# A change to a kernel

A Trainium2 kernel in raw Bass. Each change is traced through the code before it is run; then its result is given, and at the end why.

## The inputs

From the reference program:

~~~python
kernel_name = 'mk_gnn_resnorm_d1_gnn_r8_35aaa1'
_drawn_inputs = setup_inputs
def setup_inputs(seed: int=0):
    np.random.seed(seed)
    _w = jnp.asarray
    def _rec_inputs():
        import jax
        import jax.numpy as jnp
        _gk = jax.random.key(seed)
        x = -0.0005121 + 1.001 * jax.random.normal(jax.random.fold_in(_gk, 1), (6250, 64), jnp.float32)
        src = jax.random.randint(jax.random.fold_in(_gk, 2), (200000,), 0, 6250, jnp.int32)
        dst = jax.random.randint(jax.random.fold_in(_gk, 3), (200000,), 0, 6250, jnp.int32)
        _o = jnp.argsort(dst, stable=True)
        src = src[_o]
        dst = dst[_o]
        edge_attr_64 = -9.77346e-05 + 0.999888 * jax.random.normal(jax.random.fold_in(_gk, 12), (200000, 64), jnp.float32)
        return (x, src, dst, edge_attr_64)
    x, src, dst, edge_attr_64 = _rec_inputs()
    def _L0_gnn_setup():
        import jax, jax.numpy as jnp
        import numpy as np
        N_NODES = 6250
        N_EDGES = 100000
        D_EDGE = 64
        D_NODE = 64
        D_IN = 2 * D_EDGE + D_NODE
        D_HID = 256
        D_OUT = 64
        key = jax.random.key(seed)
        ks = jax.random.split(key, 6)
        node_feat = jax.random.normal(ks[0], (N_NODES, D_NODE), dtype=jnp.float32)
        edge_feat = jax.random.normal(ks[1], (N_EDGES, D_EDGE), dtype=jnp.float32)
        senders = jax.random.randint(ks[2], (N_EDGES,), 0, N_NODES, dtype=jnp.int32)
        receivers = jax.random.randint(ks[3], (N_EDGES,), 0, N_NODES, dtype=jnp.int32)
        W1 = jax.random.normal(ks[4], (D_IN, D_HID), dtype=jnp.float32) * (1.0 / np.sqrt(D_IN))
        b1 = jnp.zeros((D_HID,), dtype=jnp.float32)
        W2 = jax.random.normal(ks[5], (D_HID, D_OUT), dtype=jnp.float32) * (1.0 / np.sqrt(D_HID))
        b2 = jnp.zeros((D_OUT,), dtype=jnp.float32)
        return {'node_feat': node_feat, 'edge_feat': edge_feat, 'senders': senders, 'receivers': receivers, 'W1': W1, 'b1': b1, 'W2': W2, 'b2': b2}
    _L0_gnn_all = _L0_gnn_setup()
    _L0_gnn_in = {k: v for k, v in _L0_gnn_all.items() if k in ('W1', 'b1', 'W2', 'b2')}
    del _L0_gnn_all
    return {'x': x, 'src': src, 'dst': dst, 'edge_attr_64': edge_attr_64, 'L0_gnn_W1': _L0_gnn_in['W1'], 'L0_gnn_b1': _L0_gnn_in['b1'], 'L0_gnn_W2': _L0_gnn_in['W2'], 'L0_gnn_b2': _L0_gnn_in['b2']}
def setup_inputs(seed=0):
    import zlib
    import numpy as np
    out = dict(_drawn_inputs(seed))
    spreads = {'L0_gnn_b1': (0.0, 0.355), 'L0_gnn_b2': (0.0, 0.281)}
    factors = {}
    for name, (base, spread) in spreads.items():
        noise = np.random.default_rng([zlib.crc32(name.encode()), seed]).standard_normal(out[name].shape)
        drawn = base * np.exp(spread * noise) if base else spread * noise
        out[name] = jnp.asarray(drawn.astype(out[name].dtype))
    for name, factor in factors.items():
        out[name] = (out[name] * factor).astype(out[name].dtype)
    return out
~~~

## The kernel

This version passes the check below. Parts that the changes do not touch are left out, as marked.

~~~python
from contextlib import ExitStack
import concourse.bass as bass
from concourse import mybir
from concourse.alu_op_type import AluOpType as ALU
N_NODES = 6250
N_EDGES = 200000
D = 64
D_HID = 256
P = 128
EPS = 1e-05
COLS = 16
QUAD = 4
QUADS = COLS // QUAD
CHUNK = P * COLS
# ... lines 15 to 17 left out
HALF = COLS // HALVES
# ... lines 19 to 32 left out
GT = 4
assert NT % (2 * GT) == 0
FIRST = 2
MINIS = 3
# ... lines 37 to 41 left out
SLOT_GROUPS = -(-N_NODES // GROUP_NODES)
NODE_PAIRS = SLOT_GROUPS // 2
# ... lines 44 to 50 left out
ALL_TILES = NODE_PAIRS * TILES
# ... lines 52 to 59 left out
SLOT_W = 3 * D + 2
# ... lines 61 to 73 left out
assert NODE_PAIRS % 2 == 1 and SLOT_GROUPS * GROUP_NODES <= TABLE_ROWS
# ... lines 75 to 77 left out
def build(nc, x, src, dst, edges, w1, b1, w2, b2, consts, out):
# ... lines 79 to 86 left out
    slot_tab = nc.dram_tensor("slot_tiles", (NODE_PAIRS, P, TILES * SLOT_W), bf16, kind="Internal").ap()
    in_tab = nc.dram_tensor("in_table", (TABLE_ROWS, D), fp32, kind="Internal").ap()
    with ExitStack() as ctx:
        def sb(name, shape, dt=fp32):
            return ctx.enter_context(nc.sbuf_tensor(name, shape, dt))
        def ps(name, shape):
            return ctx.enter_context(nc.psum_tensor(name, shape, fp32))
        def sem(name):
            return ctx.enter_context(nc.semaphore(name))
        cst = sb("cst", [P, 3 * P + 4 + SLOT_COLS + NODE_PAIRS + SLOT_GROUPS])
        ident = cst[:, 0:P]
# ... lines 98 to 103 left out
        pair_first = cst[:, 3 * P + 3 + SLOT_COLS:3 * P + 3 + SLOT_COLS + NODE_PAIRS]
        group_slot = cst[:, 3 * P + 3 + SLOT_COLS + NODE_PAIRS:3 * P + 3 + SLOT_COLS + NODE_PAIRS + SLOT_GROUPS]
        minus_limit = cst[:, 3 * P + 3 + SLOT_COLS + NODE_PAIRS + SLOT_GROUPS:]
        iota_h = sb("iota_h", [P, SLOT_COLS], fp16)
        above_bf = sb("above_bf", [P, P], bf16)
        nothing = sb("nothing", [P, 6 * D], bf16)
# ... lines 110 to 130 left out
        flag_i = sb("flag_i", [P, 1], i32)
        feat = [sb(f"feat{b}", [P, COLS, D]) for b in range(2)]
        rest = sb("rest", [P, COLS, D])
        parts_flat = [sb(f"parts{b}", [P, COLS * (1 + SLOT_W)], bf16) for b in range(2)]
        parts = [flat[:, :].rearrange("p (c w) -> p c w", c=COLS) for flat in parts_flat]
        same = [sb(f"same{b}", [P, QUAD, P], bf16) for b in range(2)]
        hot_flat = [sb(f"onehot{b}", [P, COLS * WINDOW], bf16) for b in range(2)]
        onehot = [flat[:, :].rearrange("p (a n w) -> p a n w", n=WINDOW, w=2) for flat in hot_flat]
        iota_twice = sb("iota_twice", [P, WINDOW, 2], bf16)
        payload = [sb(f"payload{b}", [P, COLS, D]) for b in range(2)]
        again_sign = [sb(f"again_sign{b}", [P, COLS]) for b in range(2)]
# ... lines 142 to 148 stand in the diff
        b2s = sb("b2s", [P, 1])
        stats = sb("stats", [P, GT, 6])
        mv = sb("mv", [P, GT, 2])
        var_eps = sb("var_eps", [P, GT])
        minus_half = sb("minus_half", [P, GT])
        in_now = sb("in_now", [P, D])
        rstd = sb("rstd", [P, GT])
        with ExitStack() as early:
            def sb_early(name, shape, dt=fp32):
                return early.enter_context(nc.sbuf_tensor(name, shape, dt))
            rows_i1 = sb_early("rows_i1", [N_CHUNKS, CHUNK], i32)
# ... lines 160 to 176 left out
        with ExitStack() as middle:
            def sb_middle(name, shape, dt=fp32):
                return middle.enter_context(nc.sbuf_tensor(name, shape, dt))
            with ExitStack() as sharing:
                to_slot = [sharing.enter_context(nc.sbuf_tensor(f"to_slot{m}", [P, MINI, SLOT_COLS], bf16)) for m in range(MINIS)]
                slots_out = [sharing.enter_context(nc.sbuf_tensor(f"slots_out{b}", [P, NODE_PAIRS, MINIS, SLOT_W], bf16))
                             for b in range(2)]
            to_node = sb_middle("to_node", [P, OH_BUFS, HOT], bf16)
            apart = sb_middle("apart", [P, APARTS, HOT], bf16)
            slot_rel = [sb_middle(f"slot_rel{r}", [P, PART_TILES]) for r in range(RING)]
            halves_sum = [sb_middle(f"halves_sum{k}", [P, HOT]) for k in range(4)]
            used = (OH_BUFS + APARTS) * HOT // 2 + RING * PART_TILES + 4 * HOT
            sb_middle("end_sharing", [P, MINIS * MINI * SLOT_COLS // 2 + NODE_PAIRS * MINIS * SLOT_W - used])
# ... lines 190 to 199 stand in the diff
        sb("room", [P, CHUNK + 2 * MINI * TILES + (3 * MINI * RANKS + MINI * BATCH_TILES + 2 * RANKS) // 2
                    + max(3 * CHUNK, (MINI + 1) * RANKS // 2)])
        psum = ps("psum", [P, 8, 512])
        bank = [psum[:, n, :] for n in range(8)]
        ps_nodes = bank[0]
        ps_pay = bank[1]
        ps_win = [[bank[2 + b][D * h:D * (h + 1), 0:WINDOW] for h in range(HALVES)] for b in range(2)]
        ps_share = bank[4:8]
        ps_y = bank[2:4]
        ps_back = bank[6:8]
        ps_fold = [bank[n][D:2 * D, 0:HOT] for n in (3, 2)]
        all_ranks = psum[:, 4:8, :].rearrange("p a k -> p (a k)")[:, 0:RANKS]
        s_cst = sem("s_cst")
        s_row = [sem(f"s_row{n}") for n in range(2)]
        s_w = sem("s_w")
        s_x = sem("s_x")
        s_xz = sem("s_xz")
        s_share_f = sem("s_share_f")
        RANK_PIECES = [(a, min(512, RANKS - a)) for a in range(0, RANKS, 512)]
        ps_totals = bank[2][0:BATCH_TILES, 0:2 * BATCHES_OF_RANKS * SLOT_GROUPS]
        ps_over = bank[2][:, 2 * BATCHES_OF_RANKS * SLOT_GROUPS:2 * BATCHES_OF_RANKS * SLOT_GROUPS + 2]
        s_first = sem("s_first")
        s_totals = sem("s_totals")
        s_one = sem("s_one")
# ... lines 224 to 260 left out
        s_slot_rel = sem("s_slot_rel")
        s_to_node = sem("s_to_node")
        s_tile = sem("s_tile")
        s_to_node_act = sem("s_to_node_act")
        s_apart = sem("s_apart")
        s_flush = sem("s_flush")
        s_fold = sem("s_fold")
        s_folded = sem("s_folded")
        s_reload = sem("s_reload")
        s_ina = sem("s_ina")
        s_agg = sem("s_agg")
# ... lines 272 to 280 stand in the diff
        s_y = sem("s_y")
        s_half = sem("s_half")
        s_yT = sem("s_yT")
        s_yTs = sem("s_yTs")
        s_st = sem("s_st")
        s_ag = sem("s_ag")
        s_mv = sem("s_mv")
        s_rs = sem("s_rs")
        s_ln = sem("s_ln")
        s_out = sem("s_out")
        PRE_WIDE = 6
# ... lines 292 to 298 left out
        class Mode:
            def __init__(self, n, cols=COLS, window=False, share=False, sums=False, only=0):
                self.n, self.cols, self.window, self.share, self.sums, self.only = n, cols, window, share, sums, only
                self.quads = [(QUAD * q, min(QUAD, cols - QUAD * q)) for q in range(-(-cols // QUAD))]
# ... lines 303 to 340 left out
        def sums_before(mode, u):
            for g in range(NODE_PAIRS - 1):
# ... lines 343 to 346 left out
        ROUNDS = -(-NODE_PAIRS // 2)
# ... lines 348 to 371 left out
        def tiles_of(t, g, lead=0):
            if isinstance(g, int) and g == GROUPS:
                return t[lead + NT * P:lead + (NT + 1) * P, :]
            return t[bass.ds(g * (GT * P) + lead, GT * P), :].rearrange("(p t) d -> p (t d)", t=GT)
        def tiles_in(g):
            return 1 if isinstance(g, int) and g == GROUPS else GT
        def tile_cols(t, g, n):
            return t[:, bass.ds(g * GT, n), :]
        def all_groups(e, group):
            for g in range(GROUPS + 1):
                group(g, g % 2)
        @block.sync
        def _(e):
# ... lines 385 to 392 left out
            def load_chunk(d, b, pads=1):
                at, parts_of = d * CHUNK, (P, P)
# ... lines 395 to 397 left out
                for h, n in enumerate(parts_of):
                    e.dma_start(feat[b][0:n, h * HALF:(h + 1) * HALF, :],
                                edges[bass.ds(at + h * HALF_EDGES, n * HALF), :].rearrange(
# ... lines 401 to 406 left out
            def step(c, i, b, mode, at):
                if not (isinstance(c, int) and c + 2 >= N_CHUNKS):
                    e.wait_ge(s_rest, c + 3)
                    load_chunk(c + 2, b)
                if mode.share:
                    e.wait_ge(s_slot_ev, CHUNK_ROUNDS * (at + 1) + BANKS)
                    e.dma_start(slot_tab[:, :, bass.ds(at * (MINIS * SLOT_W), MINIS * SLOT_W)].rearrange("g p w -> p g w"),
                                slots_out[b][:, :, :, :].rearrange("p g m w -> p g (m w)")).then_inc(s_slot_out[b], 16)
                if mode is SUMMING:
                    for k in range(RING, PARTS * NODE_PAIRS):
                        if SUM_FROM[at] < first_tile(k - RING + 1) <= SUM_FROM[at + 1]:
                            e.wait_ge(s_tile, first_tile(k - RING + 1) + OH_BUFS)
                            load_part(k // PARTS, k % PARTS)
            for b in range(2):
# ... lines 421 to 428 stand in the diff
            with nc.allow_non_contiguous_dma(reason="64 biases, twice"):
                for h in range(2):
                    e.dma_start(b2s[D * h:D * (h + 1), :], b2.rearrange("(n a) -> n a", a=1)).then_inc(s_w, 16)
            def first_pieces(i):
                assert PART_FROM[RING] <= MINIS * 2 * (SHARE_PAIRS // 2)
                if i == 0:
                    for b in range(2):
                        e.wait_ge(s_slot_out[b], 16 * (SHARE_PAIRS // 2 + 1))
                for k in (2 * i, 2 * i + 1):
                    p, z = divmod(k, PIECES)
                    lo, hi = PART_FROM[p:p + 2]
# ... lines 440 to 446 left out
            e.dma_start(xs[:, 0:NT, :].rearrange("p (g t) d -> p g (t d)", t=GT),
                        x[0:NT * P, :].rearrange("(g p t) d -> p g (t d)", p=P, t=GT)).then_inc(s_x, 16)
            e.dma_start(xs[0:REST, NT, :], x[NT * P:, :]).then_inc(s_x, 16)
            summing_loop(e, step)
            def load_table(g, b, k, s):
                n = tiles_in(g)
                e.dma_start(tabs[b][:, k, 0:n * D], tiles_of(out_tab, g, k * TABLE_ROWS)).then_inc(s, 16)
# ... lines 454 to 485 left out
            def group(g, b):
                if g + 2 <= GROUPS:
                    e.wait_ge(s_sum, g + 1)
# ... lines 489 to 491 left out
        def _(e):
            e.sem_inc(s_free, 1)
            e.memset(aggT[:, :], 0.0).then_inc(s_wadd, 1)
# ... lines 495 to 502 left out
            def add_chunk(c, i, b, mode, at):
                e.wait_ge(s_tgt, c + 1)
                for t in range(mode.cols):
                    if t % QUAD == 0:
                        e.wait_ge(s_ev, quad_no(c, mode) + t // QUAD + 3)
                    at = bass.IndirectOffsetOnAxis(ap=target[b][:, t:t + 1], axis=0)
                    if mode.window:
# ... lines 510 to 513 left out
                        e.indirect_dma_start(out_tab, at, payload[b][:, t, :], None,
                                             element_offset=k * TABLE_ROWS * D, compute_op=ALU.add).then_inc(s_tab[k], 16)
                    else:
                        e.wait_ge(s_in, 16 * (COLS * (c - N_CHUNKS) + t + 1))
                        e.nop(nofuse=True)
                        e.indirect_dma_start(in_tab if mode is BY_DST else out_tab, at, payload[b][:, t, :], None,
                                             compute_op=ALU.add).then_inc(s_in, 16)
                    if t == QUAD - 1:
                        e.sem_inc(s_free, 1)
            def add_pair(i, mode, at):
                for b in range(2):
                    add_chunk(2 * i + b, i, b, mode, at)
# ... lines 526 to 542 left out
            def group(g, b):
                e.wait_ge(s_ag, g + 1)
                e.tensor_tensor(rstd[:, 0:tiles_in(g)], var_eps[:, 0:tiles_in(g)], minus_half[:, 0:tiles_in(g)],
                                ALU.pow).then_inc(s_rs, 1)
                e.wait_ge(s_ln, g + 1)
                if g == GROUPS:
                    e.dma_start(out[NT * P:N_NODES, :], xs[0:REST, NT, :]).then_inc(s_out, 16)
                else:
                    e.dma_start(tiles_of(out, g), tile_cols(xs, g, GT).rearrange("p r d -> p (r d)")).then_inc(s_out, 16)
            all_groups(e, group)
            e.wait_ge(s_out, 16 * (GROUPS + 1))
        @block.scalar
        def _(e):
# ... lines 556 to 558 left out
            def code_rows(n, q):
                code, own = quad_rows(n, q)
                e.activation(code, own, ACT.Copy, bias=float(CODE)).then_inc(s_rows_code[n], 1)
            for n in range(2):
                e.wait_ge(s_row[n], 64)
                e.activation(rows_f[n][:, :], rows_i[n][:, :], ACT.Copy).then_inc(s_f[n], 1)
                if n == 0:
                    code_rows(0, 0)
            for w, (n, a, z) in enumerate(TBATCH):
                e.wait_ge(s_tp, w + 1)
                e.activation(cols_f[n][:, :, a:z].rearrange("p c j -> p j c"),
                             bank[w % 4][:, 0:(z - a) * N_CHUNKS].rearrange("p (j c) -> p j c", c=N_CHUNKS),
                             ACT.Copy).then_inc(s_te, 1)
            def split_hi(i, c, b):
                e.wait_ge(s_feat[b], 32 * (i + 1))
                e.wait_ge(s_quad, QUADS * c + 1)
                e.activation(parts[b][:, :, 1:1 + D], feat[b][:, :, :], ACT.Copy).then_inc(s_hi, 1)
            def put_nodes(s, b):
                e.activation(parts[b][:, SHARE_FROM:COLS, 1 + 3 * D:1 + SLOT_W],
                             share_nodes[:, bass.ds(s, 1), :, :].rearrange("p a k w -> p (a k) w"),
                             ACT.Copy).then_inc(s_nodes_in, 1)
            def split_mid(c, b):
                e.wait_ge(s_rest, c + 3)
                e.activation(parts[b][:, :, 1 + D:1 + 2 * D], rest[:, :, :], ACT.Copy).then_inc(s_mid, 1)
            def slots(i, s, b, rounds):
                for r in rounds:
# ... lines 585 to 588 left out
                    n = min(2, NODE_PAIRS - g)
                    e.activation(slots_out[b][:, g:g + n, m, :],
                                 ps_share[r % BANKS][:, 0:n * SLOT_W].rearrange("p (g w) -> p g w", w=SLOT_W),
                                 ACT.Copy).then_inc(s_slot_ev, 1)
            def chunk(c, i, b, mode, at, ahead=True):
                ahead = ahead and not is_final(c)
                before = sums_before(mode, at)
                if ahead and not mode.share:
                    split_hi(i + b, c + 1, 1 - b)
                for q in range(QUADS):
                    if q < len(mode.quads):
# ... lines 600 to 604 left out
                        e.activation(payload[b][:, t:t + n, :], quad[:, :, 1:D + 1], ACT.Copy)
                        e.activation(again_sign[b][:, t:t + n], quad[:, :, 0], ACT.Sign, bias=minus_limit,
                                     scale=unweight).then_inc(s_ev, 1)
                    if mode.sums:
                        tiles_to_nodes(at, q)
# ... lines 610 to 613 left out
                    if mode.share:
                        if q == 0:
                            split_hi(i + b, c + 1, 1 - b)
                            put_nodes(at + 1, 1 - b)
                        rounds = range(MINIS * q, MINIS * q + MINIS)
                        slots(i, at, b, rounds[:MID_AFTER])
                        if q == 1:
                            split_mid(c + 1, 1 - b)
                        slots(i, at, b, rounds[MID_AFTER:])
            def to_far(g, i):
# ... lines 624 to 628 left out
                e.activation(apart[:, n % APARTS, :], iota_h[:, 0:HOT], ACT.Abs, bias=slot_rel[p % RING][:, k:k + 1],
                             scale=-1.0).then_inc(s_apart, 1)
            def from_far(g, i):
# ... lines 632 to 634 left out
                e.activation(to_node[:, node_buf(g, i), :], apart[:, n % APARTS, :], ACT.Relu, bias=1.0,
                             scale=-1.0).then_inc(s_to_node_act, 1)
            def tiles_to_nodes(u, q):
# ... lines 638 to 642 left out
                for part in range(len(ends) + 1):
# ... lines 644 to 646 left out
                    for k in range(0, len(mine), APARTS):
                        for at in mine[k:k + APARTS]:
                            to_far(*at)
                        for at in mine[k:k + APARTS]:
                            from_far(*at)
            def flush(g):
# ... lines 653 to 656 left out
                for k in range(4):
                    last = e.activation(halves_sum[k][:, :], ps_share[k][:, 0:HOT], ACT.Copy)
                    if k % 2:
                        last.then_inc(s_flush, 1)
            def put_sums(g, h, c):
                e.wait_ge(s_fold, 2 * g + (h + 2))
                e.activation(aggT[D:2 * D, bass.ds(g * PAIR_NODES + GROUP_NODES * h, GROUP_NODES)], ps_fold[c % 2],
                             ACT.Copy).then_inc(s_folded, 1)
# ... lines 665 to 670 left out
            e.activation(share_f[:, :, :].rearrange("p k (c m) -> p k c m", m=MINIS),
                         cols_f[0][:, FIRST:END_SHARE, SHARE_FROM:COLS].rearrange("p c (m k) -> p k c m", m=MINIS),
                         ACT.Copy).then_inc(s_share_f, 1)
# ... lines 674 to 677 left out
            for n in range(BATCHES_OF_RANKS):
                for j, (a, w) in enumerate(RANK_PIECES):
                    e.wait_ge(s_ranks, len(RANK_PIECES) * n + j + 1)
                    e.activation(first_slot[:, :, :].rearrange("p g t -> p (g t)")[:, a:a + w], all_ranks[:, a:a + w],
                                 ACT.Copy).then_inc(s_first, 1)
# ... lines 683 to 686 left out
            flush(NODE_PAIRS - 1)
            e.wait_ge(s_pre, PRE_FLAG)
            again = e.value_load(flag_i[0:1, 0:1], min_val=0, max_val=1)
            with e.If(again > 0):
                prologue(PAIRS)
                with e.Fori(PAIRS, 2 * PAIRS - 1) as i:
                    for b in range(2):
                        chunk(2 * i + b, i, b, BY_DST, None)
                for b in range(2):
                    chunk(4 * PAIRS - 2 + b, 2 * PAIRS - 1, b, BY_DST, None, b == 0)
                prologue(2 * PAIRS)
                with e.Fori(2 * PAIRS, 2 * PAIRS + SHARE_PAIRS - 1) as i:
                    for b in range(2):
                        chunk(2 * i + b, i, b, SHARE_BY_SRC, None)
# ... lines 701 to 711 stand in the diff
                    e.wait_ge(s_o, g - 1)
                for m in range(2):
                    e.wait_ge(s_h, 2 * g + m + 1)
                    e.activation(hid[b][:, m, 0:n * P].rearrange("h (t p) -> h t p", t=n),
                                 bank[4 + m][:, 0:n * P].rearrange("h (p t) -> h t p", t=n), ACT.Relu,
                                 bias=b1s[:, m:m + 1]).then_inc(s_relu, 1)
            def biased(g, b):
                rows, cols = (P, 2 * P) if g < GROUPS else (D, P)
                e.wait_ge(s_o, g + 1)
                if g >= 2:
                    e.wait_ge(s_yT, g - 1)
                e.activation(yT[b][0:rows, 0:cols], ps_y[b][0:rows, 0:cols],
                             ACT.Identity, bias=b2s[0:rows, :]).then_inc(s_yTs, 1)
            def group(g, b):
# ... lines 726 to 740 stand in the diff
            steps = [0]
            def step(ins):
                steps[0] += 1
                ins.then_inc(s_pre, 1)
                e.wait_ge(s_pre, steps[0])
            e.memset(zeros[:, :, :], 0.0).then_inc(s_zero, 1)
            e.memset(ones[:, :], 1.0).then_inc(s_one, 1)
            e.memset(minus_half[:, :], -0.5)
            step(e.memset(win_at[:, :, :], 0))
            for s, first in ((s_wadd, 1), (s_rest, 2), (s_quad, QUADS + 1),
                             (s_tile, OH_BUFS), (s_slot, CHUNK_ROUNDS), (s_slot_ev, BANKS), (s_flush, 2), (s_fold, 1), (s_folded, 1), (s_to_node_act, 1),
# ... lines 752 to 754 left out
            e.tensor_copy(ident_bf[:, :], ident).then_inc(s_one, 1)
# ... lines 756 to 758 left out
            e.tensor_tensor(fold_mat[:, :], ident[:, 0:D], ident[:, D:2 * D], ALU.add)
# ... lines 760 to 767 left out
            e.tensor_scalar(spare_row[:, :], part_no, float(SPARE), None, ALU.add).then_inc(s_one, 1)
            def code_rows(q):
                code, own = quad_rows(0, q)
                e.tensor_scalar(code, own, CODE, None, ALU.add).then_inc(s_rows_rest, 1)
# ... lines 772 to 779 left out
            for h in range(HALVES):
                last = e.tensor_scalar(diag[:, h, :], ident[0:N_CHUNKS, 0:N_CHUNKS], lowest[:, h:h + 1], None, ALU.mult)
# ... lines 782 to 785 left out
            step(e.tensor_scalar(cols_code[0][:, :, :], cols_f[0][:, :, :], float(CODE), None, ALU.add))
            e.wait_ge(s_b, 1)
            lows = HALVES * N_CHUNKS
            step(e.tensor_copy(base[:, :, :].rearrange("p h c -> p (h c)"), bank[7][:, 0:lows]))
            step(e.tensor_copy(win_at[:, 1:, :].rearrange("p c h -> p h c"),
                               bank[7][0:1, 0:lows].rearrange("p (h c) -> p h c", h=HALVES)))
            step(e.tensor_reduce(is_wide[:, :], bank[7][:, lows:lows + HALVES], AX.X, ALU.max))
# ... lines 793 to 795 left out
            for h in range(HALVES):
                cols = slice(HALF * h, HALF * (h + 1))
                last = e.scalar_tensor_tensor(rel[:, :, cols], cols_f[1][:, :, cols], shift[:, 0:1],
                                              base[:, h, :].rearrange("p (c k) -> p c k", k=1).to_broadcast(
                                                  [P, N_CHUNKS, HALF]), ALU.add, ALU.subtract)
# ... lines 801 to 822 left out
            def nodes_of(n):
# ... lines 824 to 827 left out
                high, both = (v[:, :, :].rearrange("p k (c m) -> p k c m", m=MINIS) for v in (node_hi_i, node_i))
                for k in range(MINI // 2 * n, MINI // 2 * (n + 1)):
                    e.tensor_copy(by_chunk[:, k, :, :, 0], high[:, k, :, :])
                    last = e.tensor_tensor(by_chunk[:, k, :, :, 1], both[:, k, :, :], high[:, k, :, :], ALU.subtract)
                step(last)
            def ranks():
                for n in range(BATCHES_OF_RANKS):
# ... lines 835 to 837 left out
                    for k in range(MINI - 1):
                        step(e.tensor_tensor(before[:, k + 1, :, :], before[:, k, :, :], in_group[:, k, :, :], ALU.add))
                    if n > 0:
                        e.wait_ge(s_totals, n)
                    step(e.tensor_tensor(counts[:, :, :], before[:, MINI - 1, :, :], in_group[:, MINI - 1, :, :], ALU.add))
# ... lines 843 to 852 left out
                    step(e.tensor_tensor(place[:, :, :, :].rearrange("p k g t -> p k (g t)"),
                                         before[:, :, :, :].rearrange("p k g t -> p k (g t)"),
                                         first_slot[:, :, :].rearrange("p (a g) t -> p a (g t)", a=1).to_broadcast(
                                             [P, MINI, RANKS]), ALU.add))
                    step(e.tensor_tensor(place[:, :, :, :], place[:, :, :, :], in_group[:, :, :, :], ALU.mult))
                    step(e.tensor_tensor(half_sum, place[:, :, 0:7, :], place[:, :, 7:14, :], ALU.add))
                    step(e.tensor_tensor(quarter_sum, half_sum[:, :, 0:3, :], half_sum[:, :, 3:6, :], ALU.add))
                    e.tensor_tensor(eighth_sum[:, :, 0, :], quarter_sum[:, :, 0, :], quarter_sum[:, :, 1, :], ALU.add)
                    step(e.tensor_tensor(eighth_sum[:, :, 1, :], quarter_sum[:, :, 2, :], half_sum[:, :, 6, :], ALU.add))
                    by_chunk = slot[:, BATCH_CHUNKS * n:BATCH_CHUNKS * (n + 1), :].rearrange("p c (m k) -> p k c m", m=MINIS)
                    eighths = [eighth_sum[:, :, h, :].rearrange("p k (c m) -> p k c m", m=MINIS) for h in range(2)]
                    for k in range(MINI):
                        last = e.tensor_tensor(by_chunk[:, k, :, :], eighths[0][:, k, :, :], eighths[1][:, k, :, :], ALU.add)
                    step(last)
            def flags():
# ... lines 868 to 873 left out
                step(e.tensor_scalar(pair_first, pair_first, shift[:, 0:1], None, ALU.add))
            def split_rest(c, b):
# ... lines 876 to 878 left out
                e.tensor_tensor(rest[:, :, :], feat[b][:, :, :], parts[b][:, :, 1:1 + D],
                                ALU.subtract).then_inc(s_rest, 1)
            def split_lo(c, b):
                e.wait_ge(s_mid, c + 1)
                e.tensor_tensor(parts[b][:, :, 1 + 2 * D:1 + 3 * D], rest[:, :, :],
# ... lines 884 to 889 left out
            def add_window(c, b, ats, h):
# ... lines 891 to 893 left out
                at = ats[h]
                e.tensor_tensor(aggT[0:D, bass.ds(at, WINDOW)], aggT[0:D, bass.ds(at, WINDOW)],
                                ps_win[1 - b][h], ALU.add).then_inc(s_wadd, 1)
# ... lines 897 to 913 left out
            def relative(g, p):
# ... lines 915 to 917 left out
                e.scalar_tensor_tensor(slot_rel[p % RING][:, 0:n], slots_in[p % RING][:, 0:n, 3 * D],
                                       pair_first[:, bass.ds(g, 1)], slots_in[p % RING][:, 0:n, 3 * D + 1],
                                       ALU.subtract, ALU.add).then_inc(s_slot_rel, 1)
            def tiles_to_nodes(tiles):
                for g, i in (divmod(n, TILES) for n in tiles):
# ... lines 923 to 927 left out
                    if i == PART_FROM[p]:
                        if p + 1 < PARTS:
                            relative(g, p + 1)
                        elif g + 1 < NODE_PAIRS:
# ... lines 932 to 939 left out
            def targets(c, b, d, mode):
                e.wait_ge(s_ev, quad_no(c, mode) + len(mode.quads) + 2)
                e.wait_ge(s_free, c + 1)
                n = mode.cols
# ... lines 944 to 1008 left out
            def chunk(c, i, b, mode, at, d=None, ahead=True):
                if mode.share:
                    sharing_chunk(c, i, b, mode, at)
                    return
                d = c if d is None else d
                if mode.sums:
                    summing_chunk(c, i, b, mode, at)
# ... lines 1016 to 1042 left out
            e.memset(xs[96:P, NT, :], 0.0).then_inc(s_xz, 1)
# ... lines 1044 to 1051 left out
            with e.If(again > 0):
                e.tensor_scalar(cols_code[1][:, :, :], cols_f[1][:, :, :], float(CODE), None, ALU.add).then_inc(s_codes, 1)
# ... lines 1054 to 1067 left out
                    chunk(c, 0, b, SHARE_BY_SRC, None, c - (2 * N_CHUNKS - FIRST), b == 0)
                e.wait_ge(s_wadd, HALVES * (N_CHUNKS + 1) + 2)
                with e.Fori(0, N_TILES) as i:
                    e.wait_ge(s_inT, i + 1)
                    cols = aggT[0:D, bass.ds(i * P, P)]
                    e.scalar_tensor_tensor(cols, bank[0][0:D, 0:P], is_wide[0:D, 0:1], cols, ALU.mult, ALU.add).then_inc(s_ina, 1)
                e.wait_ge(s_ina, N_TILES + 1)
                e.wait_ge(s_reload, 16 * OUT_TABLES * 2)
            e.wait_ge(s_wadd, HALVES * (N_CHUNKS + 1) + 2)
            e.sem_inc(s_in_ready, 1)
            def sum_tables(g, b):
                n = tiles_in(g)
# ... lines 1080 to 1089 stand in the diff
                if g >= 2:
                    e.wait_ge(s_ln, g - 1)
                if g < GROUPS:
                    back = ps_back[b][:, 0:2 * P].rearrange("p (t h d) -> p h t d", h=2, d=D)
                    mine, own = (v.rearrange("p (h t) d -> p h t d", h=2) for v in (y[b], tile_cols(xs, g, n)))
                    e.tensor_tensor(mine, own, back, ALU.add).then_inc(s_y, 1)
                else:
                    e.tensor_tensor(y[b][:, 0:1, :], tile_cols(xs, g, n),
                                    ps_back[b][:, 0:D].rearrange("p (t d) -> p t d", d=D), ALU.add).then_inc(s_y, 1)
                e.wait_ge(s_y, g + 1)
                for t in range(n):
                    last = e.bn_stats(stats[:, t, :], y[b][:, t, :])
                last.then_inc(s_st, 1)
                e.wait_ge(s_st, g + 1)
                for t in range(n):
                    last = e.bn_aggr(mv[:, t, :], stats[:, t, :])
# ... lines 1106 to 1124 stand in the diff
            for w, (n, a, z) in enumerate(TBATCH):
                if w == 0:
                    e.wait_ge(s_cst, 16)
                if a == 0:
                    e.wait_ge(s_f[n], 1)
                if w >= 4:
                    e.wait_ge(s_te, w - 3)
                for j in range(a, z):
                    last = e.transpose(bank[w % 4][:, (j - a) * N_CHUNKS:(j - a + 1) * N_CHUNKS],
                                       rows_f[n][:, j // HALF * HALF_EDGES + j % HALF:(j // HALF + 1) * HALF_EDGES:HALF], ident[0:N_CHUNKS, 0:N_CHUNKS])
                last.then_inc(s_tp, 1)
# ... lines 1136 to 1138 left out
            e.matmul(bank[7][:, 0:lows], ones[0:N_CHUNKS, :], diag[:, :, :].rearrange("p h c -> p (h c)"), start=True, stop=True)
            e.matmul(bank[7][:, lows:lows + HALVES], ones[0:N_CHUNKS, :], wide[:, :], start=True, stop=True).then_inc(s_b, 1)
            e.wait_ge(s_te, 2 * BATCHES)
            e.wait_ge(s_pre, PRE_EARLY)
            def ranks():
                flat = counts[:, :, :].rearrange("p g t -> p (g t)")
                first_slots = slot_row[:, :, :].rearrange("p g t -> p (g t)")
                for n in range(BATCHES_OF_RANKS):
                    e.wait_ge(s_pre, PRE_GROUPS[n])
                    e.wait_ge(s_first, len(RANK_PIECES) * n)
                    for j, (a, w) in enumerate(RANK_PIECES):
                        e.matmul(bank[4 + j][:, 0:w], above_bf[:, :], flat[:, a:a + w], start=True, stop=False)
                        e.matmul(bank[4 + j][:, 0:w], ones_bf[0:1, :], first_slots[:, a:a + w], start=False,
# ... lines 1152 to 1174 left out
            def slot_round(s, b, r):
# ... lines 1176 to 1181 left out
                for g in range(first, min(first + 2, NODE_PAIRS)):
# ... lines 1183 to 1187 left out
            def sum_tiles(g, i):
# ... lines 1189 to 1192 left out
                both = (i, i + 1)
                for j in both:
# ... lines 1195 to 1199 left out
                def product(j, k, h, bank_no, cols, begin, end):
                    p, rows = part_of(j), halves[h]
                    return e.matmul(ps_share[bank_no + h][cols, 0:HOT],
                                    slots_in[p % RING][rows, j - PART_FROM[p], D * k:D * (k + 1)],
                                    to_node[rows, node_buf(g, j), :], start=begin, stop=end)
                for j in both:
# ... lines 1206 to 1210 left out
                for j in both:
                    cols = slice(D * (j % 2), D * (j % 2 + 1))
                    for h in range(2):
                        last = product(j, 2, h, 2, cols, j < 2, j >= TILES - 2)
                last.then_inc(s_tile, 2)
            def fold(g, h, c):
# ... lines 1217 to 1219 left out
                e.wait_ge(s_folded, 2 * g + (h + 1))
                e.matmul(ps_fold[c % 2], fold_mat[:, :], halves_sum[h][:, :], start=True, stop=False)
                e.matmul(ps_fold[c % 2], fold_mat[:, :], halves_sum[2 + h][:, :], start=False, stop=True).then_inc(s_fold, 1)
            def chunk(c, i, b, mode, at, d=None):
                d = c if d is None else d
                before = sums_before(mode, at)
# ... lines 1226 to 1228 left out
                for q in range(QUADS):
# ... lines 1230 to 1250 left out
                    if mode.share:
                        for r in range(MINIS * q, MINIS * q + MINIS):
                            slot_round(at, b, r)
                    if mode.window:
                        if q == QUADS - 1:
                            if mode.sums and sums_before(mode, at - 1) is not None:
                                e.wait_ge(s_folded, 2 * sums_before(mode, at - 1) + 3)
                            sum_windows(c, b)
                        if mode.sums:
                            for n in unit_tiles(at, q)[::2]:
# ... lines 1261 to 1263 left out
            e.matmul(bank[3][:, 0:WINDOW], nothing[:, 0:P], nothing[:, 0:WINDOW], start=True, stop=True)
# ... lines 1265 to 1272 left out
            with e.If(again > 0):
                e.wait_ge(s_codes, 1)
                e.wait_ge(s_rows_code[1], QUADS)
                with e.Fori(PAIRS, 2 * PAIRS) as i:
                    for b in range(2):
                        chunk(2 * i + b, i, b, BY_DST, None, 2 * i + b - N_CHUNKS)
                with e.Fori(2 * PAIRS, 2 * PAIRS + SHARE_PAIRS) as i:
                    for b in range(2):
                        chunk(2 * i + b, i, b, SHARE_BY_SRC, None, 2 * i + b - (2 * N_CHUNKS - FIRST))
                with e.Fori(0, N_TILES) as i:
                    e.wait_ge(s_inl, 16 * i + 16)
# ... lines 1284 to 1309 stand in the diff
                    e.wait_ge(s_yTs, g - 1)
                sides, cols = (2, 2 * P) if g < GROUPS else (1, P)
                for m in range(2):
                    for h in range(sides):
                        last = e.matmul(ps_y[b][D * h:D * (h + 1), 0:cols], w2s[:, m, :], hid[b][:, m, cols * h:cols * (h + 1)],
                                        start=(m == 0), stop=(m == 1))
                last.then_inc(s_o, 1)
            def back(g, b):
                e.wait_ge(s_yTs, g + 1)
                if g >= 2:
                    e.wait_ge(s_y, g - 1)
                if g < GROUPS:
                    for t in range(2):
                        last = e.transpose(ps_back[b][:, P * t:P * (t + 1)], yT[b][:, P * t:P * (t + 1)], ident)
                else:
                    last = e.transpose(ps_back[b][:, 0:D], yT[b][0:D, 0:P], ident[0:D, 0:D])
# ... lines 1326 to 1349 stand in the diff
    from concourse import bacc
    from concourse.bass_utils import run_bass_kernel_spmd
    part = np.arange(P, dtype=np.float32)[:, None]
    consts = np.concatenate([np.eye(P, dtype=np.float32), np.tile(part.T, (P, 1)),
                             np.exp2(POW - part), np.exp2(part - POW - 3), part, (part < part.T),
                             np.tile(np.arange(SLOT_COLS), (P, 1)),
                             np.arange(NODE_PAIRS)[None, :] * PAIR_NODES + (part >= SLOTS) * GROUP_NODES,
                             np.tile(np.arange(SLOT_GROUPS) * SLOTS, (P, 1)),
                             np.full((P, 1), -2.5 / 8)], axis=1).astype(np.float32)
    inputs = {"x": x, "src": src, "dst": dst, "edge_attr": edge_attr_64, "w1": L0_gnn_W1, "b1": L0_gnn_b1,
              "w2": L0_gnn_W2, "b2": L0_gnn_b2, "consts": consts}
# ... lines 1361 to 1368 left out
~~~

## The check

Each version is built for the chip and then run in the instruction-level simulator with its race detector on. The run must end, and the outputs must be finite and agree with the reference within bounds. A version can fail by a data race, a semaphore race, a deadlock, NaN or inf, wrong values, a read of memory that it has not written, or a refusal by the build. The simulator fills memory that was never written with NaN and refuses most reads of bytes that still belong to an earlier tile.

## Change 1, to the kernel above

~~~diff
--- before.py
+++ after.py
@@ -142,7 +142,7 @@
         aggT = sb("aggT", [2 * D, TABLE_ROWS])
         target = [sb(f"target{b}", [P, COLS], i32) for b in range(2)]
         w1io = sb("w1io", [P, D_HID])
-        w1xo = sb("w1xo", [P, D_HID])
+        w1xx = sb("w1xx", [P, D_HID])
         fold_mat = sb("fold_mat", [P, D])
         w2s = sb("w2s", [P, 2, D])
         b1s = sb("b1s", [P, 2])
@@ -190,10 +190,10 @@
             slots_in = [sb_middle(f"slots_in{r}", [P, PART_TILES, SLOT_W], bf16) for r in range(RING)]
             xs = sb_middle("xs", [P, N_TILES, D])
         tabs = [feat[b][:, :, :].rearrange("p (k t) d -> p k (t d)", k=OUT_TABLES) for b in range(2)]
-        x_out = [rest[:, 2 * GT * b:2 * GT * (b + 1), :].rearrange("p (t w) d -> p t (w d)", w=2) for b in range(2)]
+        tab_sum = [rest[:, GT * b:GT * (b + 1), :].rearrange("p t d -> p (t d)") for b in range(2)]
         hid = [payload[b][:, :, :].rearrange("p (m t) d -> p m (t d)", m=2) for b in range(2)]
-        xT_both = parts_flat[0][:, 0:4 * GT * P].bitcast(fp32)
-        xT = [xT_both[:, GT * P * b:GT * P * (b + 1)] for b in range(2)]
+        xT_both = parts_flat[0][:, 0:2 * GT * P].bitcast(fp32)
+        xT = [xT_both[:, GT // 2 * P * b:GT // 2 * P * (b + 1)] for b in range(2)]
         yT_both, y_both = (hot_flat[n][:, :].bitcast(fp32) for n in range(2))
         yT = [yT_both[:, 2 * P * b:2 * P * (b + 1)] for b in range(2)]
         y = [y_both[:, GT * D * b:GT * D * (b + 1)].rearrange("p (t d) -> p t d", d=D) for b in range(2)]
@@ -272,9 +272,10 @@
         GROUPS = NT // GT
         s_load = [sem(f"s_load{b}") for b in range(2)]
         s_sum = sem("s_sum")
-        s_xg = sem("s_xg")
+        s_added = sem("s_added")
         s_nt = sem("s_nt")
         s_cat = sem("s_cat")
+        s_xt = sem("s_xt")
         s_h = sem("s_h")
         s_relu = sem("s_relu")
         s_o = sem("s_o")
@@ -421,8 +422,8 @@
                 load_chunk(b, b)
             early_chunks(step)
             e.dma_start(w1io[:, :], w1[0:2 * D, :]).then_inc(s_w, 16)
-            e.dma_start(w1xo[0:D, :], w1[2 * D:3 * D, :]).then_inc(s_w, 16)
-            e.dma_start(w1xo[D:2 * D, :], w1[D:2 * D, :]).then_inc(s_w, 16)
+            for h in range(2):
+                e.dma_start(w1xx[D * h:D * (h + 1), :], w1[2 * D:3 * D, :]).then_inc(s_w, 16)
             e.dma_start(w2s[:, :, :], w2.rearrange("(a p) n -> p a n", p=P)).then_inc(s_w, 16)
             with nc.allow_non_contiguous_dma(reason="256 biases, once"):
                 e.dma_start(b1s[:, :], b1.rearrange("(a p) -> p a", p=P)).then_inc(s_w, 16)
@@ -701,11 +702,11 @@
                 for b in range(2):
                     chunk(2 * (2 * PAIRS + SHARE_PAIRS - 1) + b, 2 * PAIRS + SHARE_PAIRS - 1, b, SHARE_BY_SRC, None, b == 0)
             def out_of_transposes(g, b):
-                n = tiles_in(g) * P
-                e.wait_ge(s_nt, g + 1)
+                rows, cols = (P, 2 * P) if g < GROUPS else (D, P)
+                e.wait_ge(s_xt, g + 1)
                 if g >= 2:
                     e.wait_ge(s_h, 2 * g - 2)
-                e.activation(xT[b][:, 0:n], bank[b][:, 0:n], ACT.Copy).then_inc(s_cat, 1)
+                e.activation(xT[b][0:rows, 0:cols], bank[b][0:rows, 0:cols], ACT.Copy).then_inc(s_cat, 1)
             def rectify(g, b):
                 n = tiles_in(g)
                 if g >= 2:
@@ -726,15 +727,16 @@
                 if g + 1 <= GROUPS:
                     rectify(g + 1, 1 - b)
                 biased(g, b)
-                if g + 2 <= GROUPS:
-                    out_of_transposes(g + 2, b)
+                if g + 3 <= GROUPS:
+                    out_of_transposes(g + 3, 1 - b)
             e.wait_ge(s_w, 16 * W_LOADS)
+            out_of_transposes(0, 0)
             for h in range(2):
                 put_sums(NODE_PAIRS - 1, h, N_CHUNKS)
-            out_of_transposes(0, 0)
+            out_of_transposes(1, 1)
             e.wait_ge(s_agg, 1)
             rectify(0, 0)
-            out_of_transposes(1, 1)
+            out_of_transposes(2, 0)
             all_groups(e, group)
         @block.vector
         def _(e):
@@ -1080,10 +1082,23 @@
                 e.wait_ge(s_load[b], 16 * OUT_TABLES * (g // 2 + 1))
                 e.tensor_tensor(tabs[b][:, 0:2, 0:n * D], tabs[b][:, 0:2, 0:n * D], tabs[b][:, 2:4, 0:n * D],
                                 ALU.add).then_inc(s_half, 1)
-                e.tensor_copy(x_out[b][:, 0:n, 0:D], tile_cols(xs, g, n)).then_inc(s_xg, 1)
                 e.wait_ge(s_half, g + 1)
-                both = [tabs[b][:, k, 0:n * D].rearrange("p (t d) -> p t d", d=D) for k in range(2)]
-                e.tensor_tensor(x_out[b][:, 0:n, D:2 * D], both[0], both[1], ALU.add).then_inc(s_sum, 1)
+                if g >= 2:
+                    e.wait_ge(s_nt, g - 1)
+                e.tensor_tensor(tab_sum[b][:, 0:n * D], tabs[b][:, 0, 0:n * D], tabs[b][:, 1, 0:n * D],
+                                ALU.add).then_inc(s_sum, 1)
+            def add_tables(g, b):
+                e.wait_ge(s_nt, g + 1)
+                e.wait_ge(s_cat, g + 1)
+                if g == 0:
+                    e.wait_ge(s_folded, 2 * NODE_PAIRS + 1)
+                n = tiles_in(g)
+                sides = min(n, 2)
+                cols = n * P // sides
+                for h in range(sides):
+                    at = aggT[D:2 * D, g * (GT * P) + h:g * (GT * P) + n * P:sides]
+                    last = e.tensor_tensor(at, at, bank[b][D * h:D * (h + 1), 2 * P:2 * P + cols], ALU.add)
+                last.then_inc(s_added, 1)
             def group(g, b):
                 n = tiles_in(g)
                 e.wait_ge(s_yT, g + 1)
@@ -1106,19 +1121,20 @@
                 last.then_inc(s_mv, 1)
                 e.wait_ge(s_mv, g + 1)
                 e.tensor_scalar(var_eps[:, 0:n], mv[:, 0:n, 1], EPS, None, ALU.add).then_inc(s_ag, 1)
+                if g + 4 <= GROUPS:
+                    sum_tables(g + 4, b)
                 if g + 3 <= GROUPS:
-                    e.wait_ge(s_nt, g + 2)
-                    sum_tables(g + 3, 1 - b)
+                    add_tables(g + 3, 1 - b)
                 e.wait_ge(s_rs, g + 1)
                 for t in range(n):
                     last = e.tensor_scalar(tile_cols(xs, g, n)[:, t, :], y[b][:, t, :], mv[:, t, 0:1], rstd[:, t:t + 1],
                                            ALU.subtract, ALU.mult)
                 last.then_inc(s_ln, 1)
             e.wait_ge(s_x, 32)
-            for b in range(2):
-                sum_tables(b, b)
-            e.wait_ge(s_nt, 1)
-            sum_tables(2, 0)
+            for g in range(4):
+                sum_tables(g, g % 2)
+                if g < 3:
+                    add_tables(g, g % 2)
             all_groups(e, group)
         @block.tensor
         def _(e):
@@ -1284,26 +1300,42 @@
                     e.wait_ge(s_ina, i + 1)
                     e.nop(nofuse=True)
                     e.transpose(bank[0][0:D, 0:P], in_now[:, :], ident).then_inc(s_inT, 1)
-            def transposes(g, b):
-                e.wait_ge(s_sum, g + 1)
-                e.wait_ge(s_xg, g + 1)
+            def x_turned(g, b):
                 if g >= 2:
                     e.wait_ge(s_cat, g - 1)
+                    e.wait_ge(s_added, g - 1)
                 n = tiles_in(g)
-                for t in range(n):
-                    last = e.transpose(bank[b][:, t:n * P:n], x_out[b][:, t, :], ident)
+                sides, turns = min(n, 2), (n + 1) // 2
+                for k in range(turns):
+                    last = e.transpose(bank[b][0:D * sides, k:turns * P:turns],
+                                       tile_cols(xs, g, n)[:, 2 * k:2 * k + sides, :].rearrange("p t d -> p (t d)"), ident)
+                last.then_inc(s_xt, 1)
+            def sum_turned(g, b):
+                e.wait_ge(s_sum, g + 1)
+                n = tiles_in(g)
+                sides, turns = min(n, 2), (n + 1) // 2
+                for k in range(turns):
+                    last = e.transpose(bank[b][0:D * sides, 2 * P + k:2 * P + turns * P:turns],
+                                       tab_sum[b][:, P * k:P * k + D * sides], ident)
                 last.then_inc(s_nt, 1)
-            def hidden_sums(g, m):
+            def hidden_own(g, b):
+                e.wait_ge(s_cat, g + 1)
+                if g > 0:
+                    e.wait_ge(s_relu, 2 * g)
                 n = tiles_in(g)
-                if g > 0:
-                    e.wait_ge(s_relu, 2 * g + m - 1)
-                e.matmul(bank[4 + m][:, 0:n * P], w1io[:, m * P:(m + 1) * P], aggT[:, g * (GT * P):g * (GT * P) + n * P],
-                         start=True, stop=False)
-            def hidden_own(g, b, m):
+                sides = min(n, 2)
+                cols = n * P // sides
+                for k in range(2):
+                    for h in range(sides):
+                        m = (k + h) % 2
+                        e.matmul(bank[4 + m][:, h:n * P:sides], w1xx[D * h:D * (h + 1), m * P:(m + 1) * P],
+                                 xT[b][D * h:D * (h + 1), 0:cols], start=True, stop=False)
+            def hidden_sums(g):
+                e.wait_ge(s_added, g + 1)
                 n = tiles_in(g)
-                e.wait_ge(s_cat, g + 1)
-                e.matmul(bank[4 + m][:, 0:n * P], w1xo[:, m * P:(m + 1) * P], xT[b][:, 0:n * P],
-                         start=False, stop=True).then_inc(s_h, 1)
+                for m in range(2):
+                    e.matmul(bank[4 + m][:, 0:n * P], w1io[:, m * P:(m + 1) * P], aggT[:, g * (GT * P):g * (GT * P) + n * P],
+                             start=False, stop=True).then_inc(s_h, 1)
             def outputs(g, b):
                 e.wait_ge(s_relu, 2 * g + 2)
                 if g >= 2:
@@ -1326,24 +1358,28 @@
                 last.then_inc(s_yT, 1)
             def group(g, b):
                 if g + 1 <= GROUPS:
-                    for m in range(2):
-                        hidden_sums(g + 1, m)
-                        hidden_own(g + 1, 1 - b, m)
+                    hidden_own(g + 1, 1 - b)
+                    hidden_sums(g + 1)
+                if g == 0:
+                    x_turned(2, 0)
+                    sum_turned(2, 0)
                 outputs(g, b)
-                if g + 2 <= GROUPS:
-                    transposes(g + 2, b)
+                if g + 3 <= GROUPS:
+                    x_turned(g + 3, 1 - b)
+                    sum_turned(g + 3, 1 - b)
                 back(g, b)
             e.wait_ge(s_in_ready, 1)
             e.wait_ge(s_w, 16 * W_LOADS)
+            e.wait_ge(s_x, 32)
+            for b in range(2):
+                x_turned(b, b)
             e.wait_ge(s_flush, 2 * NODE_PAIRS + 2)
             for m in range(2):
                 fold(NODE_PAIRS - 1, m, N_CHUNKS)
-                hidden_sums(0, m)
-            transposes(0, 0)
-            transposes(1, 1)
-            for m in range(2):
-                hidden_own(0, 0, m)
-            e.wait_ge(s_folded, 2 * NODE_PAIRS + 1)
+            hidden_own(0, 0)
+            for b in range(2):
+                sum_turned(b, b)
+            hidden_sums(0)
             all_groups(e, group)
 def kernel(x, src, dst, edge_attr_64, L0_gnn_W1, L0_gnn_b1, L0_gnn_W2, L0_gnn_b2):
     import numpy as np
~~~

### Trace

1. The diff, in its order.
- `w1xo` becomes `w1xx`, same shape.
- `x_out` becomes `tab_sum`, inside `rest`; `xT` is halved to 256 columns per buffer, inside `parts_flat[0]`.
- Semaphores: `s_xg` goes; `s_added` and `s_xt` come.
- Sync: the last rows of w1 are loaded twice, into partitions 0-63 and 64-127.
- Scalar: `out_of_transposes` waits `s_xt`, copies `bank[b][0:rows, 0:cols]`, and runs one group further ahead.
- Vector: `sum_tables` writes `tab_sum`; new `add_tables` adds `bank[b]` columns 256 and up into `aggT[D:2*D]`.
- Tensor: `x_turned` and `sum_turned` write the halves of `bank[b]`; `hidden_own` now opens banks 4 and 5, and `hidden_sums` closes them.

2. Weights. Are all of `w1xx` and the load count right? Two loads of 64 rows fill 128 partitions. With `w1io` the count stays three, so `16 * W_LOADS` holds. Both Tensor and Scalar wait for `s_w`. Closed.

3. Shapes. 6250 nodes give 48 full tiles and 106 rows, so `GROUPS` is 12 and group 12 has one tile. `parts_flat[0][:, 0:1024]` as fp32 is 512 wide, and 256 go to each `xT[b]`. `tab_sum[b]` is 4*64 = 256 wide, and `P * k + D * sides` ends at 256 for k = 1. In group 12, `sides` and `turns` are 1, giving 64 rows by 128 columns. All fit.

4. Node order. Node 4p+t sits in partition p, tile t. `x_turned` puts tile 2k+h in rows 64h.. at column 2p+k. Column j of side h is thus node 2j+h, which matches `bank[4 + m][:, h:n * P:sides]` and the stepped `aggT` slice. The out-table sum meets `w1io` rows 64-127, that is `w1[D:2*D]`, as it did in `w1xo`. The indexing is right.

5. New readers of `xs`. Tensor waits `s_x` at 32, which is both loads in full. Vector zeroes rows 96-127 of the last tile in `e.memset(xs[96:P, NT, :], 0.0).then_inc(s_xz, 1)`; rows 96-105 are then loaded over. The sync wait on `s_xz` is in left-out lines. Vector overwrites group g of `xs` only after `s_yT` at g+1, which Tensor reaches after turning that group. That side closes.

6. Opening trips, for deadlock. Tensor does x_turned(0) and x_turned(1), making `s_xt` 2. Scalar's out(0) makes `s_cat` 1, and then it serves `put_sums`. The second fold needs `s_folded` at 2g+2, which the first `put_sums` gives. hidden_own(0) needs `s_cat` 1. sum_turned(0) needs `s_sum` 1 and makes `s_nt` 1. add_tables(0) needs `s_nt` 1, `s_cat` 1 and `s_folded` at 2*NODE_PAIRS+1, all of which arrive. Sum(1), sum_turned(1) and hidden_sums(0) follow. The source of `s_agg` is left out, but its wait is unchanged.

7. Middle trip, g = 5. Tensor's hidden_own(6) needs `s_cat` 7 (Scalar group 3) and `s_relu` 12 (rectify(5), Scalar group 4). hidden_sums(6) needs `s_added` 7 (Vector group 3). sum_turned(8) needs `s_sum` 9, made by sum_tables(8) in Vector group 4. Vector's add_tables(8) needs `s_nt` 9, made by Tensor before back(5), and `s_cat` 9, made by Scalar after biased(5). No cycle.
Last trips: sum_tables(12) runs at g = 8 and add_tables(12) at g = 9. Every group is served once.

8. Buffer reuse. `tab_sum[b]` for g waits `s_nt` at g-1, so its reader of g-2 is done. The tables are reloaded after `s_sum`, which follows both reads. `xT[b]` waits `s_h` at 2g-2; that count comes from hidden_sums(g-2), behind hidden_own(g-2), and MATMULs complete in order by the Trainium skill's TensorE page. Closed.

9. `bank[b]`: is anything unordered across engines? `x_turned(g)` waits for `s_cat` and `s_added` of g-2, and `add_tables` waits `s_cat` as well as `s_nt`, so Vector and Scalar do not meet there. But `sum_turned(g)` waits only `s_sum`, while Scalar's out(g) waits `s_xt` and, for g >= 2, `s_h` at 2g-2, which comes before `sum_turned(g)`. For g = 0, hidden_own(0) puts `s_cat` 1 in between. For g = 1, and for g >= 2 where `sum_turned` follows `x_turned` at once, Tensor can write columns 256 and up while Scalar reads columns 0-255 of the same bank. The bytes differ, but the skill's PSUM page calls two engines in one bank and quadrant a collision. It stays open as a fault that needs the two to overlap in time.

10. The accumulation in banks 4 and 5. With sides 2, `m = (k + h) % 2` gives this order: (h0, bank 4), (h1, bank 5), (h0, bank 5), (h1, bank 4). Each has `start=True`, and each writes only every second column of the bank. What does the second start do to the first one's columns?
By the PSUM page, a first-flag matmul clears the written-bits over the whole 2 KiB bank in the quadrants it writes, not just at its own columns. All four write 128 output partitions, hence every quadrant.
Bank 4: the even columns are written and marked. Then the odd start clears all bits and marks only the odd columns. The even data remains, with bits clear.
Bank 5: odd first, then even, so the odd columns are left clear.

11. The next writer is `hidden_sums`, with `start=False, stop=True` over all 512 columns. Where a bit is clear it overwrites. In bank 4 every even node loses its x·W1 term; in bank 5 every odd node does. Can `aggT` make up for it? Its rows hold only the two aggregates; x entered through `xT` alone. No other matmul comes between. So in groups 0 to 11 half of the hidden units of every node lack the node's own features. `rectify` then reads these finite sums. The residual adds x to the output but does not restore the hidden term. Only group 12, with one side, accumulates properly.

12. The same four matmuls have contraction 64, with operands on partitions 0-63 or 64-127: two row tiles. The second and third both write bank 5 back to back, a pairing that the skill warns can collide. That too depends on overlap.

13. `add_tables` operands: one PSUM input at partition 0 or 64 and one SBUF input and output at 64. Legal for Vector. Early out(0) writes `parts_flat[0]`; `s_xt` comes after Tensor's earlier reads in queue order, and MATMULs complete in order. Closed.

14. Weighing. No cycle and no bad shape was found. By the PSUM page's written-bits rule, the lost partial sums in step 11 follow on a chip on every schedule. The bank overlaps of steps 9 and 12 need the accesses to coincide, and could be reported earlier if they do. The forecast is finite but wrong outputs, with a PSUM conflict as the second possibility.

Verdict before the run: it gives wrong values (chance of passing: 12 in 100).

### Result

The version failed with a data race.

~~~text
PsumBankConflict: PSUM bank conflict (core 0): PE WRITE(psum) and the earlier PE WRITE(psum) both use PSUM bank 5, partitions 0-31, and nothing orders them: the earlier instruction is PE instruction #23252 and engine PE is only synchronized with PE instructions through #23248. PSUM collision: two Tensor Engine matmuls from different row tiles (stationary operands at SBUF partitions 64 and 0, tiling mode 64x128) write the same PSUM bank quadrant (partitions 0-127 and 0-127) without ordering. The PE array runs different row tiles of one tiling mode concurrently; on trn2 this is NRT error 1004 (PSUM_COLLISION) at 4 or more fp32 columns per matmul and silently wrong sums at 1-2 columns.
Prior Instruction I-25762 :  PE Matmult out=[dt.float32@psum_set+2561:[[4096, 128], [2, 256]]] in=[dt.float32@parts0_set+99840:[[1560, 64], [1, 256]], dt.float32@w1xx_set+16512:[[256, 64], [1, 128]]] start_tensor_calc=True stop_tensor_calc=False tile_size=(64, 128) tile_position=(64, 0) 
Current Instruction I-25763 :  PE Matmult out=[dt.float32@psum_set+2560:[[4096, 128], [2, 256]]] in=[dt.float32@parts0_set:[[1560, 64], [1, 256]], dt.float32@w1xx_set+128:[[256, 64], [1, 128]]] start_tensor_calc=True stop_tensor_calc=False tile_size=(64, 128) tile_position=(0, 0) 
~~~

## Trying a fix

Step 12 found this pairing: I-25762 (row tile 64) and I-25763 (row tile 0) write bank 5, synchronized only through #23248. A wait between the `k` passes orders them. Steps 10 and 11 need one start per bank; step 9 needs `sum_turned` behind `s_cat`.

~~~diff
--- before.py
+++ after.py
@@ -277,4 +277,5 @@
         s_cat = sem("s_cat")
         s_xt = sem("s_xt")
+        s_own = sem("s_own")
         s_h = sem("s_h")
         s_relu = sem("s_relu")
@@ -1312,4 +1313,5 @@
                 last.then_inc(s_xt, 1)
             def sum_turned(g, b):
+                e.wait_ge(s_cat, g + 1)
                 e.wait_ge(s_sum, g + 1)
                 n = tiles_in(g)
@@ -1327,8 +1329,12 @@
                 cols = n * P // sides
                 for k in range(2):
+                    if k > 0:
+                        e.wait_ge(s_own, 2 * g + sides)
                     for h in range(sides):
                         m = (k + h) % 2
-                        e.matmul(bank[4 + m][:, h:n * P:sides], w1xx[D * h:D * (h + 1), m * P:(m + 1) * P],
-                                 xT[b][D * h:D * (h + 1), 0:cols], start=True, stop=False)
+                        own = e.matmul(bank[4 + m][:, h:n * P:sides], w1xx[D * h:D * (h + 1), m * P:(m + 1) * P],
+                                       xT[b][D * h:D * (h + 1), 0:cols], start=(k == 0 or sides == 1), stop=False)
+                        if k == 0:
+                            own.then_inc(s_own, 1)
             def hidden_sums(g):
                 e.wait_ge(s_added, g + 1)
~~~

Both matmuls of pass 0 finish before pass 1 swaps the banks. Pass 1 leaves the written-bits alone and overwrites its clear columns, so `hidden_sums` adds everywhere; group 12, with one side, starts both banks. The count is 2 per group, then 25. `s_cat` at g + 1 needs only `x_turned(g)` and earlier work, so no cycle arises. Risks are the one extra semaphore and faults that the first stop hid. Chance of passing: 84 in 100.

The patched version passed the check.

The pass bears out the patch as a whole (not run on a chip); the start flags and the `s_cat` wait were not tested alone. One sentence of the try is wrong: pass 1 does not leave the written-bits alone. Without a start it clears none, but it sets those of the columns that it overwrites, and that is why `hidden_sums` then adds there too. The patch cures the fault and leaves the two row tiles of one pass free to run concurrently. It gives up the overlap of the two passes, and of `sum_turned` with Scalar's copy. In group 12 the `s_own` wait is more than needed: its two matmuls share a row tile and use different banks.

## Why change 1 failed

The deciding rule is in the message and on the PSUM page of the Trainium skill: different row tiles of one tiling mode may not write one bank and quadrant at once, and software must order them. Disjoint columns do not help.

Before the change, `hidden_sums` and `hidden_own` each contracted over all 128 partitions, so these matmuls brought no two row tiles to bank 4 or bank 5.

A chip would be harmed: that page measured error 1004 from four fp32 columns up, and here there are 256.

The trace in hindsight. Step 12 found the pair, but its last sentence and step 14 discounted it as needing the accesses to coincide. That was the wrong weight. The four matmuls had no wait between them, and the skill's TensorE page has different row tiles starting about 4 ns apart, so overlap is the designed behaviour. The checker asks whether anything orders the pair, and it meets that pair before `hidden_sums`, where step 11's loss takes effect.

Steps 10 and 11 hold by the written-bits rule, but no run shows the wrong values they predict. The patched version removes that loss too: with two sides, the second pass no longer starts its banks.

Step 9 is sound as a missing order and was weighed the same way. The first run stopped without reporting it, and the patched version closes it with the `s_cat` wait.

To carry over. When a change splits a matmul's contraction into row tiles, here at partitions 0 and 64, list each matmul's row tile and PSUM bank in issue order: writes from different row tiles of one tiling mode to one bank and quadrant, with nothing ordering them, are a fault whether or not they overlap in a given run, even at disjoint columns. Then check that a second `start=True` in a bank and quadrant does not clear the bits of a group still open there.
